# A change to a kernel

A Trainium2 kernel in raw Bass. Each change is traced through the code before it is run; then its result is given, and at the end why.

## The inputs

From the reference program:

~~~python
kernel_name = 'mk_xattn_ffn_d1_seqx_r4_475a6a'
~~~

The reference program's inputs, by name, type and shape:

~~~text
x: float32 [2, 512, 512]
ctx_2048: float32 [2, 1024, 512]
L0_xattn_q_w: float32 [512, 512]
L0_xattn_q_b: float32 [512]
L0_xattn_k_w: float32 [512, 512]
L0_xattn_k_b: float32 [512]
L0_xattn_v_w: float32 [512, 512]
L0_xattn_v_b: float32 [512]
L0_xattn_k_img_w: float32 [512, 512]
L0_xattn_k_img_b: float32 [512]
L0_xattn_v_img_w: float32 [512, 512]
L0_xattn_v_img_b: float32 [512]
L0_xattn_o_w: float32 [512, 512]
L0_xattn_o_b: float32 [512]
L0_xattn_norm_q_w: float32 [512]
L0_xattn_norm_k_w: float32 [512]
L0_xattn_norm_k_img_w: float32 [512]
L0_ffn_in_gamma: float32 [512]
L0_ffn_in_beta: float32 [512]
L0_ffn_agg_w: float32 [512, 512]
L0_ffn_agg_b: float32 [512]
L0_ffn_pn_gamma: float32 [512]
L0_ffn_pn_beta: float32 [512]
L0_ffn_d1_w: float32 [512, 2048]
L0_ffn_d1_b: float32 [2048]
L0_ffn_d2_w: float32 [2048, 512]
L0_ffn_d2_b: float32 [512]
L0_ffn_bc_w: float32 [512, 512]
L0_ffn_bc_b: float32 [512]
L0_ffn_gate_w: float32 [512, 512]
L0_ffn_gate_b: float32 [512]
L0_ffn_out_gamma: float32 [512]
L0_ffn_out_beta: float32 [512]
~~~

## The kernel

This version passes the check below. Parts that the changes do not touch are left out, as marked.

~~~python
from contextlib import ExitStack
import numpy as np
import concourse.bass as bass
from concourse import mybir
F32 = mybir.dt.float32
F32R = mybir.dt.float32r
ALU = mybir.AluOpType
ACT = mybir.ActivationFunctionType
AX = mybir.AxisListType
P = 128
D = 512
KC = D // P
NB = 2
TOK = 512
KEYS = 1024
IMG = 257
IMG_CHUNK = IMG // P
NH = 16
HD = D // NH
HPG = P // HD
NG = NH // HPG
QH = TOK // 2
NU = 2 * NB * NG
CH = KEYS // P
PAIRS = 6
NP = 4
ORDER = (3, 4, 5, 6, 7, 2, 0, 1)
N_ADDED = 5
HALF_1_DONE = 1 + max(ORDER.index(c) for c in range(4, 8))
NX = 4
XS = 6
FOLDED = range(0, 7)
LATE_AT = (33, 38, 43, 48, 53, 58, 62, 68)
MIX_DVE = (7,)
LAST = 7
BIAS_LATE = (1, 1, 1, 5, 2)
STAT_LATE = (0, 0, 2, 2, 0)
MIX_LATE = (0, 0, 2, 2, 2)
F_AT = (110, 114, 117, 120, 124)
LEAD = 4
PAIRED = range(0, 8)
HID = 2048
K_STEPS = 4
O_AT = ((38, 40), (67, 66), (101, 102))
EPS_LN = 1e-5
EPS = 1e-6
SCALE = 1.0 / float(np.sqrt(np.float32(HD)))
COLS = ['L0_xattn_q_b', 'L0_xattn_k_b', 'L0_xattn_k_img_b', 'L0_xattn_norm_q_w', 'L0_xattn_norm_k_w',
        'L0_xattn_norm_k_img_w', 'L0_xattn_v_b', 'L0_xattn_v_img_b', 'L0_ffn_in_gamma', 'L0_ffn_in_beta',
        'L0_ffn_pn_gamma', 'L0_ffn_pn_beta']
QB, KB, KIB, NQ, NK, NKI, VB, VIB, ING, INB, PNG, PNB = range(len(COLS))
ROWS = ['L0_xattn_o_b', 'L0_ffn_gate_b', 'L0_ffn_out_gamma', 'L0_ffn_out_beta']
R_O, R_GATE, R_OG, R_OB = range(4)
TAIL = [('f_norm', 5), ('f_stat2', 2), ('weigh', NU - 1), ('f_out', 2), ('f_mix', 3), ('f_bias', 3), ('f_bias', 4), ('f_gate', 4, 0), ('f_gate', 4, 1),
        ('f_stat2', 3), ('f_out', 3), ('f_exp', 4), ('f_sig', 4), ('f_mix', 4), ('f_bias', 5),
        ('o', 3, 0), ('x_stat', 6), ('x_norm', 6), ('f_bias', 6), ('f_turn', 5), ('o', 3, 1), ('f_turn', 6), ('x_stat', 7), ('x_norm', 7), ('f_bias', 7), ('f_stat2', 4),
        ('f_gate', 5, 0), ('f_gate', 5, 1), ('f_exp', 5), ('f_sig', 5), ('f_mix', 5), ('f_out', 4), ('f_turn', 7),
        ('f_gate', 6, 0), ('f_gate', 6, 1), ('f_exp', 6), ('f_sig', 6), ('f_mix', 6), ('f_gate', 7, 0), ('f_stat2', 5),
        ('f_gate', 7, 1), ('f_exp', 7), ('f_out', 5), ('f_sig', 7), ('f_stat2', 6), ('f_mix', 7), ('f_stat2', 7),
        ('f_out', 6), ('f_out', 7)]
def make_plan():
    plan = []
    add = lambda *e: plan.append(e)
    def proj(tile, ocs=range(KC)):
        kind = TILES[tile]
        for oc in ocs:
            for piece in range(2 if kind[0] == 'k' and kind[2] == 0 else 1):
                add('proj', tile, oc, piece)
    def v(b, chunks):
        for c in chunks:
            if c == IMG_CHUNK:
                add('vimg', b)
                add('vstore', b, c)
            add('v', b, c)
            add('vstore', b, c if c < IMG_CHUNK else c + 1)
    split = lambda name: add('split', SPLIT_OF[name])
    for kc in range(KC):
        add('split', 2 * kc)
        add('split', 2 * kc + 1)
        add('k01', kc)
    add('consts')
    split('c00')
    split('wki')
    proj(0)
    for oc in range(KC):
        add('proj', 1, oc, 1)
    split('wvi')
    add('proj', 1, 0, 0)
    add('proj', 1, 1, 0)
    split('wv')
    add('sumsq', 0)
    add('proj', 1, 2, 0)
    add('proj', 1, 3, 0)
    add('xstat', 1)
    add('xnorm', 1)
    for c in range(4):
        v(0, (c,))
        add('norm', 0, c)
        if c == 1:
            split('wq')
        if c == 1:
            add('sumsq', 1)
    v(0, (4,))
    add('xstat', 0)
    add('norm', 1, 0)
    v(0, (5,))
    for n in range(4):
        add('xT', 1, n)
    add('norm', 1, 1)
    v(0, (6,))
    add('xnorm', 0)
    add('norm', 1, 2)
    v(0, (7,))
    add('norm', 1, 3)
    proj(2, (0, 1, 2))
    for n in range(4):
        add('xT', 0, n)
    proj(2, (3,))
    add('load_k', 0, 1)
    add('load_k', 0, 0)
    split('c10')
    proj(3, (0,))
    add('sumsq', 2)
    proj(3, (1,))
    add('norm', 2, 0)
    add('load_q', 0)
    proj(3, (2,))
    add('norm', 2, 1)
    proj(3, (3,))
    add('late_ctx')
    add('norm', 2, 2)
    add('norm', 2, 3)
    proj(4, (0,))
    add('sumsq', 3)
    add('norm', 3, 0)
    proj(4, (1,))
    split('c11a')
    split('c11b')
    proj(4, (2,))
    add('norm', 3, 1)
    proj(4, (3,))
    add('norm', 3, 2)
    add('norm', 3, 3)
    add('load_k', 1, 1)
    add('load_k', 1, 0)
    add('load_q', 1)
    for oc in range(KC):
        proj(5, (oc,))
        if oc == 2:
            add('sumsq', 4)
        if oc == 3:
            add('norm', 4, 0)
        add('S1', oc)
    before = {0: (('norm', 4, 1),), 1: (('sumsq', 5), ('norm', 4, 2)), 2: (('norm', 4, 3), ('norm', 5, 0)),
              3: (('norm', 5, 1), ('norm', 5, 2), ('load_v', 0)), 4: (('norm', 5, 3),), 5: (('load_k', 2, 1), ('load', 2)), 6: (('load_v', 1),)}
    for c in range(CH):
        v(1, (c,))
        for e in before.get(c, ()):
            add(*e)
        add('S1', KC + c)
        if c == 3:
            add('maxes', 0)
        if c == 5:
            add('shift', 0)
        if c == 6:
            add('spread', 0)
    ahead = 8 + LEAD
    extra, post = {}, {}
    def at(step, *e):
        extra.setdefault(step, []).append(e)
        if e[0] == 'ch_stat':
            post.setdefault(step, []).append(('ch_rstd', e[1]))
    def behind(step, *e):
        post.setdefault(step, []).append(e)
    def summed(step, *e):
        behind(step, *e)
        behind(step, 'ch_stat', e[1] + 3)
        at(step + 1, 'ch_rstd', e[1] + 3)
    at(67, 'ch_row')
    at(69, 'ch_stat', 0)
    at(70, 'ch_ln', 0)
    at(70, 'ch_stat', 1)
    at(71, 'ch_ln', 1)
    at(72, 'ch_turn', 0)
    for k in range(K_STEPS):
        s = 8 * (9 + k)
        if k == 0:
            behind(s + 1, 'ch_agg', 0)
            at(s + 2, 'ch_gather')
            at(s + 2, 'ch_stat', 2)
        behind(s + 2, 'ch_ln', 2 + k)
        at(s + 3, 'ch_copy', 2 + k)
        at(s + 4, 'ch_turn', 1 + k)
        for kc in range(KC):
            at(s + 5, 'ch_d1', k, kc)
        at(s + 6, 'ch_gelu', k)
        at(s + 7, 'ch_hT', k)
        for m in range(KC):
            at(s + 8, 'ch_d2', k, m)
        if k < K_STEPS - 1:
            summed(s + 9, 'ch_sum', k)
        else:
            behind(s + 9, 'ch_sum', k)
            behind(s + 9, 'ch_copy', 3 + k)
    s = 8 * (9 + K_STEPS) + 2
    behind(s, 'ch_turn', 1 + K_STEPS)
    behind(s + 1, 'ch_bc')
    s += 4
    at(s, 'ch_spread', 0)
    at(s + 1, 'ch_spread', 1)
    at(s, 'res2')
    at(s, 'f_terms')
    for f in range(5):
        s = F_AT[f]
        for n, e in ((1, ('f_norm', f)), (2, ('f_turn', f)), (3, ('f_gate', f, 0)), (4, ('f_gate', f, 1)),
                     (5, ('f_exp', f)), (6, ('f_sig', f)), (6 + MIX_LATE[f], ('f_mix', f)), (BIAS_LATE[f], ('f_bias', f)), (8 + STAT_LATE[f], ('f_stat2', f)), (9 + STAT_LATE[f], ('f_out', f))):
            if s + n < 8 * NU - 1:
                older = extra.setdefault(s + n, [])
                older.insert(1 if e == ('f_gate', f, 1) and older[:1] == [('f_gate', f, 0)] else 0, e)
    for k in range(3):
        for n in range(2):
            if (k, n) == (2, 0):
                behind(O_AT[k][n], 'o', k, n)
            else:
                extra.setdefault(O_AT[k][n], []).insert(0, ('o', k, n))
    assert max(extra) < 8 * NU
    values = 0
    def loads(r):
        if r % 8 == 5 and r // 8 + 3 < NU:
            add('load_k', r // 8 + 3, 1)
        if r % 8 == 0 and r > 0 and r // 8 + 2 < NU:
            add('load', r // 8 + 2)
        if r % 8 == 1 and r // 8 + 1 < NU and r > 8:
            add('load_v', r // 8 + 1)
    def value_products(end):
        nonlocal values
        while values < end:
            add('PV', values)
            values += 1
            if values % 8 == 0:
                u = values // 8 - 1
                if u not in FOLDED or values // 8 in PAIRED:
                    add('sums', u)
                add('attn', u)
                if u not in FOLDED and values // 8 not in PAIRED:
                    add('attn_log', u)
                    add('attn_exp', u)
# ... lines 248 to 258 left out
    def maxima(t):
        if t % 8 == 0 and t // 8 <= NU:
            add('maxes', t // 8 - 1)
        if t < 8 * NU:
            add('S1', t)
    r = 0
    while r < 8 * NU + 2:
# ... lines 266 to 293 left out
        value_products(min(r, 8 * NU))
        if r % 8 == 1 and r // 8 - 1 in FOLDED:
            add('sums', r // 8 - 1)
            add('attn_log', r // 8 - 1)
        if r % 8 == 2 and r // 8 - 1 in FOLDED:
            add('attn_exp', r // 8 - 1)
        if t % 8 == 0 and t // 8 <= NU:
            add('maxes', t // 8 - 1)
        fillers(r)
        if r % 8 == (3 if r // 8 - 1 in FOLDED else 1) and 8 < r < 8 * NU:
            add('weigh', r // 8 - 1)
        if t < 8 * NU:
# ... lines 306 to 313 left out
TILES = [('k', 0, 1), ('k', 0, 0), ('q', 1), ('q', 0), ('k', 1, 0), ('k', 1, 1)]
TILE_TOKENS = (0, 1, 1, 0, 1, 0)
PIECES = [(n, kc) for kc in range(KC) for n in ('c01', 'wk')]
SPLITS = [n for n, kc in PIECES] + ['c00', 'wki', 'wvi', 'wv', 'wq', 'c10', 'c11a', 'c11b']
SPLIT_OF = {n: i for i, n in enumerate(SPLITS)}
W0 = 1
WARM = 14
JOBS = {'xT': 'dve', 'proj': 'act', 'sumsq': 'act', 'v': 'act', 'vimg': 'act', 'shift': 'shift', 'o': 'dve',
        'ch_turn': 'dve', 'ch_agg': 'act', 'ch_d1': 'dve', 'ch_hT': 'act', 'ch_d2': 'act', 'ch_sum': 'act',
        'ch_bc': 'dve', 'ch_spread': 'dve', 'f_turn': 'act', 'f_gate': 'dve'}
PV_BANK = 3
SUM_BANK = 6
SHARED_BANK = 7
def build(nc, T, out):
# ... lines 328 to 340 left out
    for n, e in enumerate(jobs):
        if e[0] == 'ch_d1' or e[0] == 'ch_turn' and 1 <= e[1] <= K_STEPS:
            bank_of[n] = SUM_BANK
    tile_bank = {n: n % 3 for n in range(2 * (8 + LEAD))}
# ... lines 345 to 350 left out
    def take(banks, who):
        bank = next(b for b in free if b in banks)
        free.remove(bank)
        free.append(bank)
        was, user[bank] = user[bank], who
        return bank, was
# ... lines 357 to 367 left out
    def adds_before(u):
        return sum(N_ADDED - 1 + (v in FOLDED) for v in range(u))
    def emptied(n):
        eng = JOBS[jobs[n][0]]
        return eng, sum(JOBS[e[0]] == eng for e in jobs[:n + 1])
    def raw_row_job(i):
        return job_at[('ch_agg', 0) if i == 2 else ('ch_sum', i - 3)]
    def before_in_bank(bank, n):
        return max((m for m in range(n) if bank_of[m] == bank), default=None)
    def pieces(tile):
        kind = TILES[tile]
        if kind[0] == 'q':
            return [('wq', 0, 512, 0, 512, QB, None)]
        if kind[2] == 1:
            return [('wk', 0, 512, 0, 512, KB, NK)]
        return [('wki', 0, IMG + 1, 0, IMG, KIB, NKI), ('wk', IMG - 1, 512, IMG, 512, KB, NK)]
    def order_of(tile):
        return (1, 0) if tile == 1 else range(len(pieces(tile)))
    def unit(u):
        k = u // NG
        return 1 - k // NB, k % NB, u % NG
    def pair_slot(u, j):
        n = 2 * u + j // 2
        return n % PAIRS, j % 2, n // PAIRS
    ctx = ExitStack()
    with ctx:
        base = (nc.sbuf_base + 63) // 64 * 64
        KB_ = 1024
        def sb(name, shape, dt, off):
            return nc.alloc_sbuf_tensor_at(name, shape, dt, offset=base + int(off))
# ... lines 398 to 468 left out
        def residual(f):
            return x2s[:, f, :] if f < XS else x2e[:, f - XS, :]
        psum = ctx.enter_context(nc.psum_tensor("psum", [P, 8, 512], F32))
        score2 = psum[:, 4:6, :].rearrange("p b n -> p (b n)")
        kscr = nc.dram_tensor("kscr", (2, NB, D, KEYS), F32).ap()
        iscr = nc.dram_tensor("iscr", (4 * HPG, HPG, KEYS), F32).ap()
        qscr = nc.dram_tensor("qscr", (2, 2, D, NB * QH), F32).ap()
        vscr = nc.dram_tensor("vscr", (NB, CH + 1, P, D), F32).ap()
        def sem(name):
            return ctx.enter_context(nc.semaphore(name))
# ... lines 479 to 516 left out
        attn_mult = sem("attn_mult")
        attn_done = sem("attn_done")
        act_order = sem("act_order")
        dve_order = sem("dve_order")
# ... lines 521 to 533 left out
        ch_norm = sem("ch_norm")
# ... lines 535 to 550 left out
        def stores_of(tiles):
            return 16 * (4 * tiles // 2)
        def v_stores(slot, chunks):
            return 16 * ((chunks - slot + 3) // 4)
        n_const, n_rows = 2, 1 + 3 + 4 + 2
        tok_of = {('k', 0, 0): 'c00', ('k', 0, 1): 'c01', ('k', 1, 0): 'c10', ('k', 1, 1): 'c11b'}
        def last_job(test):
            return max(n for n, e in enumerate(jobs) if test(e))
# ... lines 559 to 573 left out
        def ctx_of(name):
            c0 = int(name[1]) * KEYS + int(name[2]) * 512
            return T['ctxT'].rearrange("(k p) n -> p k n", p=P)[:, :, c0:c0 + 512]
        def mixes(f):
            return sum(m not in MIX_DVE for m in range(f + 1))
        def x2n_of(f):
            return (x2n_done, f + 1) if f < XS else (x2n_last, f - XS + 1)
# ... lines 581 to 584 left out
            def load_w(name):
                sp.dma_start(w_in[name][:], T[name].rearrange("(k p) n -> p k n", p=P)).then_inc(in_loaded[name], 16)
            def load_c(name):
                sp.dma_start(c_in[name][:], ctx_of(name)).then_inc(in_loaded[name], 16)
            def load_x(h):
                for b in range(NB):
                    sp.dma_start(xin[:, 4 * h + 2 * b:4 * h + 2 * b + 2, :], x_t[:, b, 2 * h:2 * h + 2, :]).then_inc(x_loaded[h], 16)
# ... lines 592 to 608 left out
            def norm(tile, oc):
                kind = TILES[tile]
                n = KC * tile + oc
                if kind[0] == 'q':
                    dst = qscr[:, kind[1], oc * P:(oc + 1) * P, :]
                else:
                    dst = kscr[:, kind[1], oc * P:(oc + 1) * P, 512 * kind[2]:512 * kind[2] + 512]
                sp.wait_ge(norm_done, n + 1)
                sp.dma_start(dst.rearrange("s p n -> p s n"), hl[:, n % 2].bitcast(F32)).then_inc(hl_stored[n % 2], 16)
            def vstore(b, c):
                i = (CH + 1) * b + c
                n = job_at[('vimg', b)] if c == IMG_CHUNK else job_at[('v', b, c - (c > IMG_CHUNK))]
                sp.wait_ge(emptied_by['act'], emptied(n)[1])
                sp.dma_start(vscr[b, c], vbuf[:, i % 4, :]).then_inc(v_stored[i % 4], 16)
# ... lines 623 to 664 left out
            def load(u):
                load_q(u)
                load_k(u, 0)
# ... lines 668 to 689 left out
                    sp.wait_ge(pv_done, 8 * (u - 1))
                sp.dma_start(vring[:, u % 2], vscr[b, :, :, P * g:P * (g + 1)].rearrange("c p n -> p c n")).then_inc(v_loaded[u % 2], 16)
            def ch_row():
                sp.wait_ge(emptied_by['dve'], emptied(job_at[('o', 1, 1)])[1])
                sp.wait_ge(chx_zero, 1)
                for b in range(NB):
                    sp.dma_start(chx[b:b + 1, :], x2s[P - 1:P, 2 * b + 1, :]).then_inc(row_loaded, 16)
            def f_out(f):
                h, b, _ = unit(NG * (f // 2))
                sp.wait_ge(out_ready, f + 1)
                sp.dma_start(out.rearrange("b (q p) d -> b q p d", p=P)[b, 2 * h + f % 2], residual(f))\
                  .then_inc(out_stored, 16)
            steps = {'norm': norm, 'vstore': vstore, 'load_k': load_k, 'load_q': load_q, 'load': load, 'load_v': load_v, 'phase2': phase2,
                     'ch_row': ch_row, 'f_out': f_out}
            for e in plan:
                if e[0] in steps:
                    steps[e[0]](*e[1:])
            sp.wait_ge(out_stored, 16 * 8)
        @block.tensor
        def _(pe):
            def open_bank(n):
                kind, m = job_after.get(n, ('job', before_in_bank(bank_of[n], n)))
                if kind == 'tile':
                    pe.wait_ge(max_done, m + 1)
                elif m is not None:
                    eng, count = emptied(m)
                    pe.wait_ge(emptied_by[eng], count)
                return psum[:, bank_of[n], :]
            def xT(h, n):
                job = job_at[('xT', h, n)]
                ps = open_bank(job)
                if (h, n) == (1, 0):
                    pe.wait_ge(const_loaded, 16 * n_const)
                pe.wait_ge(xn_done, 4 * (1 - h) + n + 1)
                for kc in range(KC):
                    mm = pe.transpose(ps[:, kc * P:(kc + 1) * P], xin[:, 4 * h + n, kc * P:(kc + 1) * P], ident[:, :])
                mm.then_inc(job_done, 1)
            def three_passes(ps, left, right):
                for kc in range(KC):
                    for a, b in ((0, 0), (0, 1), (1, 0)):
                        mm = pe.matmul(ps, left(a, kc), right(b, kc), start=(kc == 0 and a + b == 0), stop=(kc == KC - 1 and a == 1))
                return mm
            pe.wait_ge(warm_ready, 1)
            for n in range(WARM):
                pe.matmul(psum[:, 7, :], hl[:, 0, 0, 0:P], hl[:, 0, 0, :], start=True, stop=True)
            def k01(kc):
                if kc == 0:
                    for (a, b), (ready, count) in zip(((0, 0), (0, 1), (1, 0)), ((w0_hi, 1), (lo_done, 1), (lo_done, 2))):
                        if a + b == 0:
                            pe.wait_ge(hi_done, 1)
                        pe.wait_ge(ready, count)
                        for oc in range(KC):
                            pe.matmul(psum[:, bank_of[job_at[('proj', 0, oc, 0)]], :], w_parts['wk'][:, a, 0, oc * P:(oc + 1) * P],
                                      token_parts[0][:, b, 0, :], start=(a + b == 0), stop=False)
                    return
                pe.wait_ge(lo_done, 2 * kc + 2)
                for oc in range(KC):
                    job = job_at[('proj', 0, oc, 0)]
                    for a, b in ((0, 0), (0, 1), (1, 0)):
                        mm = pe.matmul(psum[:, bank_of[job], :], w_parts['wk'][:, a, kc, oc * P:(oc + 1) * P],
                                       token_parts[0][:, b, kc, :], start=False, stop=(kc == KC - 1 and a == 1))
                    if kc == KC - 1:
                        mm.then_inc(job_done, 1)
            def proj(tile, oc, piece):
                if tile == 0:
                    return
                kind = TILES[tile]
                w, c0, c1 = pieces(tile)[piece][:3]
                job = job_at[('proj', tile, oc, piece)]
                ps = open_bank(job)
                if oc == 0 and tile == 1:
                    pe.wait_ge(lo_done, SPLIT_OF['c00' if piece == 1 else 'wki'] + 1)
                elif oc == 0 and piece == 0:
                    if kind[0] == 'q':
                        pe.wait_ge(emptied_by['dve'], emptied(job_at[('xT', kind[1], 3)])[1])
                        pe.wait_ge(lo_done, SPLIT_OF['wq'] + 1)
                    else:
                        pe.wait_ge(lo_done, max(SPLIT_OF[tok_of[kind]], SPLIT_OF['wki']) + 1)
                x = token_parts[TILE_TOKENS[tile]]
                wt = w_parts[w]
                three_passes(ps[:, 0:c1 - c0], lambda a, kc: wt[:, a, kc, oc * P:(oc + 1) * P],
                             lambda a, kc: x[:, a, kc, c0:c1]).then_inc(job_done, 1)
            def sumsq(tile):
                ps = open_bank(job_at[('sumsq', tile)])
                if tile == 0:
                    pe.wait_ge(ones_ready, 1)
                pe.wait_ge(sumsq_added, (KC - 1) * (tile + 1))
                pe.matmul(ps, inv_d[:, :].to_broadcast([P, P]), ssum[:, :], start=True, stop=True).then_inc(job_done, 1)
            def v_job(job, b, c, w):
                ps = open_bank(job)
                pe.wait_ge(lo_done, SPLIT_OF[w] + 1)
                pe.wait_ge(lo_done, SPLIT_OF[tok_of['k', b, c // 4]] + 1)
                x = token_parts[1 - c // 4]
                wt = w_parts[w]
                t0 = (c % 4) * P
                three_passes(ps, lambda a, kc: x[:, a, kc, t0:t0 + P], lambda a, kc: wt[:, a, kc, :]).then_inc(job_done, 1)
            def v(b, c):
                v_job(job_at[('v', b, c)], b, c, 'wvi' if c < IMG_CHUNK else 'wv')
            def vimg(b):
                v_job(job_at[('vimg', b)], b, IMG_CHUNK, 'wvi')
            def bank_before_attention(bank):
                eng, count = emptied(before_in_bank(bank, last_v + 1))
                pe.wait_ge(emptied_by[eng], count)
            def S1(t):
                u, s = t // 8, t % 8
                half, j = 1 - s // 4, s % 4
                slot, jj, rnd = pair_slot(u, j)
                if s == 0:
                    pe.wait_ge(q_loaded[u % 3], 48 * (u // 3 + 1))
                if j == 0:
                    pe.wait_ge(k_loaded[half][u % 3], 48 * (u // 3 + 1))
                for qt in range(2):
                    n = 2 * t + qt
                    if n < 3:
                        bank_before_attention(n)
                    elif tile_after[n][0] == 'tile':
                        pe.wait_ge(max_done, tile_after[n][1] + 1)
                    else:
                        eng, count = emptied(tile_after[n][1])
                        pe.wait_ge(emptied_by[eng], count)
                    pe.matmul(psum[:, tile_bank[n], :], qst[0:96, slot, jj, qt * P:(qt + 1) * P],
                              kst[0:96, slot, jj, half * 512:(half + 1) * 512], start=True, stop=True).then_inc(s1_done, 1)
            def S2(r):
                u, c = r // 8, r % 8
                if r == 0:
                    bank_before_attention(4)
                    bank_before_attention(5)
                if c == 0 and u < 3:
                    pe.wait_ge(ind_placed[u], 16)
                if c == 0:
                    pe.wait_ge(shift_written, u + 1)
                k0 = ORDER[c] * P
                for j in range(HPG):
                    slot, jj, _ = pair_slot(u, j)
                    if r > 0 and j % 2 == 0:
                        pe.wait_ge(exp2_done, 2 * r - 1 + j // 2)
                    mm = pe.matmul(score2[:, j * QH:(j + 1) * QH], kst[0:96 + 4 * HPG, slot, jj, k0:k0 + P],
                                   qst[0:96 + 4 * HPG, slot, jj, :], start=True, stop=True)
                    if j % 2 == 1:
                        mm.then_inc(s2_done, 1)
            def PV(r):
                u, c = r // 8, r % 8
                if c == 0:
                    pe.wait_ge(v_loaded[u % 2], 16 * (u // 2 + 1))
                    if u == 0:
                        bank_before_attention(PV_BANK)
                        bank_before_attention(SUM_BANK)
                    else:
                        pe.wait_ge(pv_emptied, u)
                pe.wait_ge(exp2_done, 2 * (r + 1))
                k = ORDER[c]
                for vc, st in ((k + 1, 1),) if k > IMG_CHUNK else ((3, 1), (2, 0)) if k == IMG_CHUNK else ((k, 0),):
                    for j in range(HPG):
                        mm = pe.matmul(psum[32 * j:32 * j + 32, PV_BANK, st * QH:(st + 1) * QH], vring[:, u % 2, vc, 32 * j:32 * j + 32],
                                       prob[:, r % NP, j * QH:(j + 1) * QH], start=(vc in (ORDER[0] + 1, 2)), stop=(vc in (3, ORDER[-1])))
                def add_sum(kind, source, st, first, last):
                    for j in range(HPG):
                        mm = pe.matmul(psum[32 * j:32 * j + 32, SUM_BANK, st * QH:(st + 1) * QH], ones[:, kind, :],
                                       source[:, j * QH:(j + 1) * QH], start=first, stop=last)
                    return mm
                if c == N_ADDED:
                    if u > 0:
                        pe.wait_ge(attn_done, u)
                    if 9 <= u < 9 + K_STEPS:
                        pe.wait_ge(gelu_in, u - 8)
                    mm = add_sum(2, prob[:, r % NP, :], 1, True, False)
                elif c == N_ADDED + 1:
                    pe.wait_ge(added_done, adds_before(u) + N_ADDED - 1)
                    add_sum(0, added, 1, False, True)
                    mm = add_sum(1, prob[:, (r - 1) % NP, :], 0, True, False)
                    if u not in FOLDED:
                        mm = add_sum(0, prob[:, r % NP, :], 0, False, False)
                elif c == N_ADDED + 2 and u not in FOLDED:
                    mm = add_sum(0, prob[:, r % NP, :], 0, False, True)
                mm.then_inc(pv_done, 1)
            def sums(u):
                if u in FOLDED:
                    pe.wait_ge(added_done, adds_before(u + 1))
                    for j in range(HPG):
                        mm = pe.matmul(psum[32 * j:32 * j + 32, SUM_BANK, 0:QH], ones[:, 0, :],
                                       (pair0, pair1)[j // 2][:, j % 2 * QH:(j % 2 + 1) * QH], start=False, stop=True)
                    mm.then_inc(sums_done, 1)
            def shift(u):
                ps = open_bank(job_at[('shift', u)])
                pe.wait_ge(negm_done, u + 1)
                for qt in range(2):
                    mm = pe.matmul(ps[0:96 + 4 * HPG, qt * P:(qt + 1) * P], negm[:, qt], identr[:, :], start=True, stop=True)
                mm.then_inc(job_done, 1)
            def o(k, n):
                ps = open_bank(job_at[('o', k, n)])
                pe.wait_ge(attn_done, NG * (k + 1))
                if k == 0:
                    pe.wait_ge(wo_loaded, 16)
                elif n == 0 and k >= 2:
                    pe.wait_ge(w_loaded, 16 * (2 * k - 2))
                for g in range(NG):
                    mm = pe.matmul(ps, attT[:, g, n * P:(n + 1) * P], wbuf[:, g, :], start=(g == 0), stop=(g == NG - 1))
                mm.then_inc(job_done, 1)
            def ch_turn(i):
                ps = open_bank(job_at[('ch_turn', i)])
                src = chx
                if i == 1 + K_STEPS:
                    pe.wait_ge(emptied_by['act'], emptied(job_at[('ch_sum', K_STEPS - 1)])[1])
                    src = th
                else:
                    pe.wait_ge(ch_norm, i + 2)
                for kc in range(KC):
                    mm = pe.transpose(ps[:, kc * 32:(kc + 1) * 32], src[:, kc * P:(kc + 1) * P], ident[0:32, 0:32])
                mm.then_inc(job_done, 1)
            def thin(ps, w):
                for kc in range(KC):
                    for j in range(4):
                        mm = pe.matmul(ps[32 * j:32 * j + 32, 0:P], tT[:, kc, :], w[:, kc, j * P:(j + 1) * P],
                                       start=(kc == 0), stop=(kc == KC - 1))
                return mm
            def ch_agg(_):
                ps = open_bank(job_at[('ch_agg', 0)])
                pe.wait_ge(w_loaded, 16)
                for j in range(4):
                    pe.matmul(ps[32 * j:32 * j + 32, 0:P], sel[32:64, :], chrow[32:64, j * P:(j + 1) * P], start=True, stop=False)
                for kc in range(KC):
                    for j in range(4):
                        mm = pe.matmul(ps[32 * j:32 * j + 32, 0:P], tT[:, kc, :], wbuf[:, kc, j * P:(j + 1) * P],
                                       start=False, stop=(kc == KC - 1))
                mm.then_inc(job_done, 1)
            def ch_d1(k, kc):
                ps = psum[:, SUM_BANK, :]
                if kc == 0:
                    open_bank(job_at[('ch_d1', k, KC - 1)])
                    pe.wait_ge(attn_done, 9 + k)
                    pe.wait_ge(emptied_by['dve'], emptied(job_at[('ch_turn', 1 + k)])[1])
                    if k == 0:
                        pe.wait_ge(late_loaded['d1'], 64)
                for j in range(4):
                    mm = pe.matmul(ps[32 * j:32 * j + 32, :], tT[:, kc, :], d1[:, kc, 512 * j:512 * (j + 1)],
                                   start=(kc == 0), stop=(kc == KC - 1))
                if kc == KC - 1:
                    mm.then_inc(job_done, 1)
            def ch_hT(k):
                ps = open_bank(job_at[('ch_hT', k)])
                pe.wait_ge(gelu_done, k + 1)
                for m in range(4):
                    mm = pe.transpose(ps[:, m * P:(m + 1) * P], hb[:, m * P:(m + 1) * P], ident[:, :])
                mm.then_inc(job_done, 1)
            def ch_d2(k, j):
                ps = psum[:, SHARED_BANK, :]
                if j == 0:
                    open_bank(job_at[('ch_d2', k, KC - 1)])
                    pe.wait_ge(emptied_by['act'], emptied(job_at[('ch_hT', k)])[1])
                    if k == 0:
                        pe.wait_ge(late_loaded['d2'], 64)
                for m in range(4):
                    mm = pe.matmul(ps[32 * m:32 * m + 32, :], hT[:, m, 32 * j:32 * j + 32], d2[:, 4 * j + m, :],
                                   start=(j == 0), stop=(j == 3))
                if j == KC - 1:
                    mm.then_inc(job_done, 1)
            def ch_sum(k):
                ps = open_bank(job_at[('ch_sum', k)])
                pe.wait_ge(emptied_by['act'], emptied(job_at[('ch_d2', k, KC - 1)])[1])
                pe.wait_ge(rows_loaded, 16 * n_rows)
                pe.matmul(ps[0:32, :], sel[:, :], hb[:, :], start=True, stop=True).then_inc(job_done, 1)
            def ch_bc():
                ps = open_bank(job_at[('ch_bc',)])
                pe.wait_ge(w_loaded, 16 * 3)
                thin(ps, wbuf).then_inc(job_done, 1)
            def ch_spread(b):
                ps = open_bank(job_at[('ch_spread', b)])
                pe.wait_ge(emptied_by['dve'], emptied(job_at[('ch_bc',)])[1])
                pe.matmul(ps, ident[0:32, b:b + 1].to_broadcast([32, P]), chx[:, :], start=True, stop=True).then_inc(job_done, 1)
            def f_turn(f):
                ps = open_bank(job_at[('f_turn', f)])
                pe.wait_ge(*x2n_of(f))
                for kc in range(KC):
                    mm = pe.transpose(ps[:, kc * P:(kc + 1) * P], x2n[:, f % NX, kc * P:(kc + 1) * P], ident[:, :])
                mm.then_inc(job_done, 1)
            def f_gate(f, half):
                if f == LAST:
                    ps = open_bank(job_at[('f_gate', f, half)])
                    if half == 0:
                        pe.wait_ge(emptied_by['act'], emptied(job_at[('f_turn', f)])[1])
                    for kc in range(KC):
                        mm = pe.matmul(ps[:, 0:QH], xTt[:, f % 2, kc, :], wg[:, kc, half * QH:(half + 1) * QH], start=(kc == 0), stop=(kc == KC - 1))
                    mm.then_inc(job_done, 1)
                    return
                ps = psum[:, bank_of[job_at[('f_gate', f, 1)]], :]
                if half == 0:
                    open_bank(job_at[('f_gate', f, 1)])
                    pe.wait_ge(emptied_by['act'], emptied(job_at[('f_turn', f)])[1])
                    if f == 0:
                        pe.wait_ge(late_loaded['wg'], 16)
                for kc in (2 * half, 2 * half + 1):
                    mm = pe.matmul(ps, xTt[:, f % 2, kc, :], wg[:, kc, :], start=(kc == 0), stop=(kc == KC - 1))
                if half == 1:
                    mm.then_inc(job_done, 1)
            steps = {'k01': k01, 'xT': xT, 'proj': proj, 'sumsq': sumsq, 'v': v, 'vimg': vimg, 'S1': S1, 'S2': S2, 'PV': PV,
                     'sums': sums, 'shift': shift, 'o': o, 'ch_turn': ch_turn, 'ch_agg': ch_agg, 'ch_d1': ch_d1, 'ch_hT': ch_hT,
                     'ch_d2': ch_d2, 'ch_sum': ch_sum, 'ch_bc': ch_bc, 'ch_spread': ch_spread, 'f_turn': f_turn,
                     'f_gate': f_gate}
            for e in plan:
                if e[0] in steps:
                    steps[e[0]](*e[1:])
        @block.scalar
        def _(act):
            for kc in range(KC):
                act.dma_start(w_in['wk'][:, kc, :], T['wk'][kc * P:(kc + 1) * P, :]).then_inc(piece_loaded[2 * kc + 1], 16)
            def late_ctx():
                act.wait_ge(job_done, last_q[0] + 1)
                for name, kc in (('c11a', slice(0, 2)), ('c11b', slice(2, 4))):
                    act.dma_start(c_in['c11'][:, kc, :], ctx_of('c11')[:, kc, :]).then_inc(in_loaded[name], 16)
            links = [0]
            def link(ins):
                links[0] += 1
                ins.then_inc(act_order, 1)
                act.wait_ge(act_order, links[0])
            def rstd(dst, var, eps):
                link(act.activation(dst, var, ACT.Ln, bias=eps))
                return act.activation(dst, dst, ACT.Exp, scale=-0.5)
            def split(i):
                src, hi, _, loaded = split_parts(i)
                if i == W0:
                    return
                act.wait_ge(loaded, 16)
                if SPLITS[i] == 'c10':
                    act.wait_ge(job_done, last_q[1] + 1)
                act.activation(hi, src, ACT.Copy).then_inc(hi_done, 1)
            def xstat(h):
                act.wait_ge(x_mean, 2 - h)
                rstd(rs[:, 4 * h:4 * h + 4], mv[:, 4 * h:4 * h + 4, 1], epsln[:, 0:1]).then_inc(x_rstd, 1)
            def xT(h, n):
                job = job_at[('xT', h, n)]
                act.wait_ge(job_done, job + 1)
                src = psum[:, bank_of[job], :].rearrange("p (k n) -> p k n", k=KC)
                act.wait_ge(job_done, job_at[('v', 0, CH - 1 if h == 0 else 3)] + 1)
                act.copy(token_parts[h][:, 0, :, n * P:(n + 1) * P], src).then_inc(xhi_done, 1)
            def proj(tile, oc, piece):
                _, c0, _, k0, k1, bias, _ = pieces(tile)[piece]
                job = job_at[('proj', tile, oc, piece)]
                if piece == order_of(tile)[0]:
                    if tile >= 1:
                        act.wait_ge(sumsq_added, (KC - 1) * (tile - 1) + max(oc, 1))
                    elif oc == 0:
                        act.wait_ge(const_loaded, 16 * n_const)
                if tile >= 2 and piece == 0:
                    act.wait_ge(norm_done, KC * (tile - 2) + oc + 1)
                act.wait_ge(job_done, job + 1)
                src = psum[:, bank_of[job], k0 - c0:k1 - c0]
                b = colp[:, bias, oc:oc + 1]
                act.activation(raw4[:, tile % 2, oc, k0:k1], src, ACT.Identity, bias=b)
                act.activation(sq4[:, oc, k0:k1], src, ACT.Square, bias=b).then_inc(emptied_by['act'], 1)
            def sumsq(tile):
                job = job_at[('sumsq', tile)]
                if tile >= 2:
                    act.wait_ge(norm_done, KC * (tile - 1))
                act.wait_ge(job_done, job + 1)
                r = rt[:, tile % 2, :]
                n = emptied(job)[1]
                act.activation(r, psum[:, bank_of[job], :], ACT.Ln, bias=epsf[:, 0:1]).then_inc(emptied_by['act'], 1)
                act.wait_ge(emptied_by['act'], n)
                act.activation(r, r, ACT.Exp, scale=-0.5).then_inc(rms_done, 1)
            def fill_vbuf(i, job, scale):
                if i >= 4:
                    act.wait_ge(v_stored[i % 4], 16 * (i // 4))
                act.wait_ge(job_done, job + 1)
                act.activation(vbuf[:, i % 4, :], psum[:, bank_of[job], :], ACT.Copy, scale=scale).then_inc(emptied_by['act'], 1)
            def v(b, c):
                fill_vbuf((CH + 1) * b + c + (c >= IMG_CHUNK), job_at[('v', b, c)], mask[:, 1:2] if c == IMG_CHUNK else 1.0)
            def vimg(b):
                fill_vbuf((CH + 1) * b + IMG_CHUNK, job_at[('vimg', b)], mask[:, 0:1])
            def S2(r):
                if r >= NP:
                    u, c = (r - NP) // 8, (r - NP) % 8
                    act.wait_ge(pv_done, r - NP + 1 + (c == N_ADDED))
                    if c < N_ADDED:
                        act.wait_ge(added_done, adds_before(u) + max(c, 1))
                    elif c > N_ADDED and u in FOLDED:
                        act.wait_ge(added_done, adds_before(u + 1))
                for n in range(2):
                    part = slice(512 * n, 512 * (n + 1))
                    act.wait_ge(s2_done, 2 * r + n + 1)
                    act.activation(prob[:, r % NP, part], score2[:, part], ACT.Exp).then_inc(exp2_done, 1)
            def attn(u):
                act.wait_ge(pv_done, 8 * (u + 1))
                if u > 0:
                    act.wait_ge(attn_done, u)
                act.copy(pvc[:].rearrange("p s n -> p (s n)"), psum[:, PV_BANK, :]).then_inc(pv_emptied, 1)
            def attn_log(u):
                if u in FOLDED:
                    act.wait_ge(sums_done, sum(v in FOLDED for v in range(u + 1)))
                sums = psum[:, SUM_BANK, :]
                act.activation(sums, sums, ACT.Ln).then_inc(sum_logged, 1)
            def attn_exp(u):
                sums = psum[:, SUM_BANK, :]
                act.wait_ge(sum_logged, u + 1)
                act.activation(sums, sums, ACT.Exp, scale=-1.0).then_inc(rsum_done, 1)
            def spread(u):
                slot = pair_slot(u, 0)[0]
                job = job_at[('shift', u)]
                rows_of = slice(96, 96 + 4 * HPG)
                act.wait_ge(job_done, job + 1)
                act.copy(qst[rows_of, slot:slot + 2].rearrange("p a b n -> p (a b) n"),
                         psum[rows_of, bank_of[job], 0:QH].rearrange("p (o n) -> p o n", o=1).to_broadcast([4 * HPG, 4, QH])).then_inc(shift_written, 1)
            def ch_rstd_of(i):
                act.wait_ge(ch_stats, i + 1)
                rstd(crs[0:32, :], cmv[0:32, 1:2], (epsln if i == 0 else epsf)[0:32, 0:1]).then_inc(ch_rstd, 1)
            def ch_gather():
                job = job_at[('ch_agg', 0)]
                act.wait_ge(job_done, job + 1)
                for j in range(1, 4):
                    ins = act.copy(psum[0:32, bank_of[job], j * P:(j + 1) * P], psum[32 * j:32 * j + 32, bank_of[job], 0:P])
                ins.then_inc(agg_raw, 1)
            def ch_copy(i):
                act.wait_ge(ch_summed, K_STEPS) if i == 2 + K_STEPS else act.wait_ge(ch_norm, i + 1)
                act.copy(th[:, :], psum[0:32, bank_of[raw_row_job(i)], :]).then_inc(emptied_by['act'], 1)
            def ch_hT(k):
                job = job_at[('ch_hT', k)]
                act.wait_ge(job_done, job + 1)
                act.copy(hT[:].rearrange("p k n -> p (k n)"), psum[:, bank_of[job], :]).then_inc(emptied_by['act'], 1)
            def ch_d2(k, j):
                if j < KC - 1:
                    return
                job = job_at[('ch_d2', k, KC - 1)]
                act.wait_ge(job_done, job + 1)
                act.copy(hb[:, :], psum[:, bank_of[job], :]).then_inc(emptied_by['act'], 1)
            def ch_gelu(k):
                act.wait_ge(gelu_in, k + 1)
                act.activation(hb[:, :], hb[:, :], ACT.Gelu).then_inc(gelu_done, 1)
                act.preload_act_table_set("natural_log_exp_and_others")
            def f_terms():
                act.wait_ge(x2_stats, XS)
                rstd(xterms[:, 0, 0:XS], mv[:, 0:XS, 1], epsln[:, 0:1]).then_inc(x2_rstd, 1)
            def x_stat(f):
                act.wait_ge(x2_stats, f + 1)
                rstd(xterms[:, 0, f:f + 1], mv[:, f, 1:2], epsln[:, 0:1]).then_inc(x2_rstd, 1)
            def f_norm(f):
                act.wait_ge(x2_terms, 1)
                if f >= NX:
                    act.wait_ge(mix_done, mixes(f - NX))
                act.activation(x2n[:, f % NX, :], residual(f), ACT.Identity, bias=xterms[:, 1, f:f + 1], scale=xterms[:, 0, f:f + 1])\
                   .then_inc(x2n_done, 1)
            def f_turn(f):
                job = job_at[('f_turn', f)]
                act.wait_ge(job_done, job + 1)
                act.copy(xTt[:, f % 2].rearrange("p k n -> p (k n)"), psum[:, bank_of[job], :]).then_inc(emptied_by['act'], 1)
            def last_sig(half):
                job = job_at[('f_gate', LAST, half)]
                z = psum[:, bank_of[job], 0:QH]
                act.wait_ge(emptied_by['dve'], emptied(job)[1])
                link(act.activation(z, z, ACT.Exp, scale=-1.0))
                link(act.activation(z, z, ACT.Ln, bias=1.0))
                act.activation(z, z, ACT.Exp, scale=-1.0).then_inc(gate_done, 1)
            def f_exp(f):
                if f == LAST:
                    last_sig(0)
                    return
                z = zt[:, f % NX, :]
                act.wait_ge(emptied_by['dve'], emptied(job_at[('f_gate', f, 1)])[1])
                act.activation(z, z, ACT.Exp, scale=-1.0).then_inc(z_exp, 1)
            def f_sig(f):
                if f == LAST:
                    last_sig(1)
                    return
                z = zt[:, f % NX, :]
                act.wait_ge(z_exp, f + 1)
                link(act.activation(z, z, ACT.Ln, bias=1.0))
                act.activation(z, z, ACT.Exp, scale=-1.0).then_inc(gate_done, 1)
            def f_stat2(f):
                act.wait_ge(f_stats, f + 1)
                rstd(frs[:, f % 2:f % 2 + 1], fmv[:, f % 2, 1:2], epsf[:, 0:1]).then_inc(f_rstd, 1)
# ... lines 1158 to 1167 left out
        def _(dve):
            links = [0]
            def link(ins):
                links[0] += 1
                ins.then_inc(dve_order, 1)
                dve.wait_ge(dve_order, links[0])
# ... lines 1174 to 1188 left out
            def consts():
                dve.wait_ge(const_loaded, 16 * n_const)
                dve.tensor_copy(identr[:, :], ident[:, :])
                dve.tensor_scalar(qw[:, :], colp[:, NQ, :], SCALE, None, ALU.mult)
                dve.tensor_tensor(vbias[:, :], colp[:, VB, :], colp[:, VIB, :], ALU.add).then_inc(qw_ready, 1)
            def stats(src, st, mean_var):
                link(dve.bn_stats(st, src))
                return dve.bn_aggr(mean_var, st)
# ... lines 1197 to 1207 left out
            def xstat(h):
                dve.wait_ge(x_loaded[h], 32)
                for n in range(4):
                    dve.bn_stats(bst[:, 4 * h + n, :], xin[:, 4 * h + n, :]).then_inc(dve_order, 1)
                links[0] += 4
                dve.wait_ge(dve_order, links[0])
                for n in range(4):
                    ins = dve.bn_aggr(mv[:, 4 * h + n, :], bst[:, 4 * h + n, :])
                ins.then_inc(x_mean, 1)
            def xnorm(h):
                dve.wait_ge(x_mean, 2 - h)
                dve.wait_ge(x_rstd, 2 - h)
                for n in range(4):
                    i = 4 * h + n
                    dve.tensor_scalar(xin[:, i, :], xin[:, i, :], mv[:, i, 0:1], rs[:, i:i + 1], ALU.subtract, ALU.mult)\
                       .then_inc(xn_done, 1)
            def xT(h, n):
                job = job_at[('xT', h, n)]
                dve.wait_ge(xhi_done, 4 * (1 - h) + n + 1)
                src = psum[:, bank_of[job], :].rearrange("p (k n) -> p k n", k=KC)
                dst = token_parts[h]
                cols = slice(n * P, (n + 1) * P)
                dve.tensor_tensor(dst[:, 1, :, cols], src, dst[:, 0, :, cols], ALU.subtract).then_inc(emptied_by['dve'], 1)
# ... lines 1231 to 1267 left out
            def weigh(u):
# ... lines 1269 to 1277 left out
                dve.scalar_tensor_tensor(attT[:, g, :], first, vbias[:, g:g + 1], pvc[:, 1, :], ALU.add, ALU.add)\
                   .then_inc(attn_done, 1)
            def o(k, n):
                job = job_at[('o', k, n)]
                f = 2 * k + n
                dve.wait_ge(res_ready, f + 1)
                dve.wait_ge(job_done, job + 1)
                dve.tensor_tensor(residual(f), psum[:, bank_of[job], :], residual(f), ALU.add).then_inc(emptied_by['dve'], 1)
                dve.wait_ge(emptied_by['dve'], emptied(job)[1])
                stats(residual(f), bst[:, f, :], mv[:, f, :]).then_inc(x2_stats, 1)
            def ch_stat(i):
                if i == 0:
                    dve.wait_ge(row_loaded, 32)
                elif i == 1:
                    dve.wait_ge(ch_norm, 1)
                elif i == 2:
                    dve.wait_ge(agg_raw, 1)
                stats(chx[:, :] if i < 2 else raw_row(i), cst[0:32, :], cmv[0:32, :]).then_inc(ch_stats, 1)
            def raw_row(i):
                return psum[0:32, bank_of[raw_row_job(i)], :]
            def ch_ln(i):
                dve.wait_ge(ch_stats, i + 1)
                dve.wait_ge(ch_rstd, i + 1)
                dve.tensor_scalar(chx[:, :], chx[:, :] if i < 2 else raw_row(i), cmv[0:32, 0:1], crs[0:32, 0:1], ALU.subtract, ALU.mult)\
                   .then_inc(ch_norm, 1)
            def ch_turn(i):
                job = job_at[('ch_turn', i)]
                dve.wait_ge(job_done, job + 1)
                for kc in range(KC):
                    src = psum[:, bank_of[job], kc * 32:(kc + 1) * 32]
                    if i == 1 + K_STEPS:
                        ins = dve.tensor_copy(tT[:, kc, :], src)
                    else:
                        ga, be = (ING, INB) if i == 0 else (PNG, PNB)
                        ins = dve.tensor_scalar(tT[:, kc, :], src, colp[:, ga, kc:kc + 1], colp[:, be, kc:kc + 1], ALU.mult, ALU.add)
                ins.then_inc(emptied_by['dve'], 1)
            def gather(dst, bank, row):
                for j in range(4):
                    cols = slice(j * P, (j + 1) * P)
                    ins = dve.tensor_tensor(dst[:, cols], psum[32 * j:32 * j + 32, bank, 0:P], chrow[row:row + 32, cols], ALU.add)
                return ins
            def ch_d1(k, kc):
                if kc < KC - 1:
                    return
                job = job_at[('ch_d1', k, KC - 1)]
                dve.wait_ge(job_done, job + 1)
                dve.tensor_tensor(hb[:, :], psum[:, bank_of[job], :], d1b[:, :], ALU.add).then_inc(gelu_in, 1)
                dve.wait_ge(gelu_in, k + 1)
                dve.engine_nop().then_inc(emptied_by['dve'], 1)
            def ch_sum(k):
                job = job_at[('ch_sum', k)]
                dve.wait_ge(tb_ready, k + 1)
                dve.wait_ge(job_done, job + 1)
                dve.tensor_tensor(raw_row(3 + k), raw_row(3 + k), th[:, :], ALU.add).then_inc(ch_summed, 1)
                dve.wait_ge(ch_summed, k + 1)
            def ch_bc():
                job = job_at[('ch_bc',)]
                dve.wait_ge(job_done, job + 1)
                gather(chx, bank_of[job], 64).then_inc(emptied_by['dve'], 1)
            def ch_spread(b):
                job = job_at[('ch_spread', b)]
                dve.wait_ge(job_done, job + 1)
                dve.tensor_copy((bcb0, bcb1)[b][:, :], psum[:, bank_of[job], :]).then_inc(emptied_by['dve'], 1)
            def f_terms():
                tiles = slice(0, XS)
                dve.wait_ge(x2_rstd, 1)
                dve.scalar_tensor_tensor(xterms[:, 1, tiles], mv[:, tiles, 0], -1.0, xterms[:, 0, tiles], ALU.mult, ALU.mult).then_inc(x2_terms, 1)
# ... lines 1345 to 1362 left out
            def x_norm(f):
                dve.wait_ge(x2_rstd, f - XS + 2)
                if f - NX not in MIX_DVE:
                    dve.wait_ge(mix_done, mixes(f - NX))
                dve.tensor_scalar(x2n[:, f % NX, :], residual(f), mv[:, f, 0:1], xterms[:, 0, f:f + 1], ALU.subtract, ALU.mult)\
                   .then_inc(x2n_last, 1)
# ... lines 1369 to 1386 left out
            def f_stat2(f):
                if f not in MIX_DVE:
                    dve.wait_ge(mix_done, mixes(f))
                stats(zt[:, f % NX, :], fst[:, f % 2, :], fmv[:, f % 2, :]).then_inc(f_stats, 1)
            def f_out(f):
                z = zt[:, f % NX, :]
                dve.wait_ge(f_stats, f + 1)
                link(dve.scalar_tensor_tensor(z, z, fmv[:, f % 2, 0:1], rows[:, R_OG, :], ALU.subtract, ALU.mult))
                dve.wait_ge(f_rstd, f + 1)
                dve.wait_ge(x2b_ready, f + 1)
                dve.scalar_tensor_tensor(residual(f), z, frs[:, f % 2:f % 2 + 1], residual(f), ALU.mult, ALU.add).then_inc(out_ready, 1)
# ... lines 1398 to 1406 left out
        def _(pool):
            links = [0]
            def link(ins):
                links[0] += 1
                ins.then_inc(pool_order, 1)
                pool.wait_ge(pool_order, links[0])
# ... lines 1413 to 1416 left out
            def sumsq(tile):
                for oc in range(1, KC):
                    pool.wait_ge(emptied_by['act'], emptied(job_at[('proj', tile, oc, order_of(tile)[-1])])[1])
                    if oc == 1 and tile >= 1:
                        pool.wait_ge(job_done, job_at[('sumsq', tile - 1)] + 1)
                    first = sq4[:, 0, :] if oc == 1 else ssum[:, :]
                    pool.tensor_tensor(ssum[:, :], first, sq4[:, oc, :], ALU.add).then_inc(sumsq_added, 1)
                    if oc < KC - 1:
                        pool.wait_ge(sumsq_added, (KC - 1) * tile + oc)
            def load_res(f):
                h, b, _ = unit(NG * (f // 2))
                pool.dma_start(residual(f), T['x'][b, (2 * h + f % 2) * P:(2 * h + f % 2 + 1) * P, :]).then_inc(res2_loaded, 16)
            def add_o_bias(f):
                pool.tensor_tensor(residual(f), residual(f), rows[:, R_O, :], ALU.add).then_inc(res_ready, 1)
            def ch_hT(k):
                if k == K_STEPS - 1:
                    pool.wait_ge(job_done, job_at[('ch_d1', k, KC - 1)] + 1)
                    for f in range(XS, 8):
                        load_res(f)
            def ch_sum(k):
                if k == K_STEPS - 1:
                    pool.wait_ge(job_done, job_at[('ch_d2', k, KC - 1)] + 1)
                    pool.dma_start(wg[:], T['wg'].rearrange("(k p) n -> p k n", p=P)).then_inc(late_loaded['wg'], 16)
            def res2():
                load_w(4)
                pool.wait_ge(res2_loaded, 16 * (8 - XS))
                for f in range(XS, 8):
                    add_o_bias(f)
            def load_w(i):
                name, reader = (None, ('agg', ('o', 1, 0)), ('wo', ('ch_agg', 0)), ('bc', ('o', 2, 1)), ('wo', ('ch_bc',)))[i]
                pool.wait_ge(job_done, job_at[reader] + 1)
                pool.dma_start(wbuf[:], T[name].rearrange("(k p) n -> p k n", p=P)).then_inc(w_loaded, 16)
            def o(k, n):
                if (k, n) == (1, 0):
                    load_w(1)
                elif (k, n) == (2, 1):
                    load_w(3)
            def PV(r):
                u, c = r // 8, r % 8
                if c == N_ADDED + 2 and u in FOLDED:
                    pool.wait_ge(exp2_done, 2 * (r + 1))
                    if u > 0:
                        pool.wait_ge(sums_done, sum(v in FOLDED for v in range(u)))
                    else:
                        for st in range(4):
# ... lines 1462 to 1478 left out
            def bias(f):
                if f == 0:
                    pool.wait_ge(res_loaded, 16 * XS)
                    pool.wait_ge(rows_loaded, 16 * n_rows)
                add_o_bias(f)
# ... lines 1484 to 1495 left out
            def ch_d1(k, kc):
                if kc > 0:
                    return
                pool.wait_ge(emptied_by['act'], emptied(raw_row_job(2 + k))[1])
                pool.tensor_tensor(th[:, :], th[:, :], chrow[0:32, :], ALU.add).then_inc(tb_ready, 1)
            def ch_ln(i):
                if i == 2:
                    load_w(2)
            def f_bias(f):
                pool.wait_ge(*x2n_of(f))
                pool.tensor_tensor(residual(f), residual(f), rows[:, R_OB, :], ALU.add).then_inc(x2b_ready, 1)
# ... lines 1507 to 1521 left out
def kernel(**inputs):
# ... lines 1523 to 1531 left out
    host = {
# ... lines 1533 to 1542 left out
        'ident': eye, 'ind': ind, 'sel': np.tile(eye[:32, :32], (4, 1)),
# ... lines 1544 to 1546 left out
    T = {n: nc.dram_tensor(n, a.shape, F32, kind="ExternalInput").ap() for n, a in arrays.items()}
    out = nc.dram_tensor("out", (NB, TOK, D), F32, kind="ExternalOutput").ap()
# ... lines 1549 to 1552 left out
~~~

## The check

Each version is built for the chip and then run in the instruction-level simulator with its race detector on. The run must end, and the outputs must be finite and agree with the reference within bounds. A version can fail by a data race, a semaphore race, a deadlock, NaN or inf, wrong values, a read of memory that it has not written, or a refusal by the build. The simulator fills memory that was never written with NaN and refuses most reads of bytes that still belong to an earlier tile.

## Change 1, to the kernel above

~~~diff
--- before.py
+++ after.py
@@ -29,7 +29,7 @@
 HALF_1_DONE = 1 + max(ORDER.index(c) for c in range(4, 8))
 NX = 4
 XS = 6
-FOLDED = range(0, 7)
+FOLDED = (0, 1, 2, 3, 4, 5, 6, 8, 9, 10, 11)
 LATE_AT = (33, 38, 43, 48, 53, 58, 62, 68)
 MIX_DVE = (7,)
 LAST = 7
@@ -887,6 +887,8 @@
                 mm.then_inc(job_done, 1)
             def ch_turn(i):
                 ps = open_bank(job_at[('ch_turn', i)])
+                if 1 <= i <= K_STEPS and i + 7 in FOLDED:
+                    pe.wait_ge(attn_done, i + 8)
                 src = chx
                 if i == 1 + K_STEPS:
                     pe.wait_ge(emptied_by['act'], emptied(job_at[('ch_sum', K_STEPS - 1)])[1])
~~~

### Trace

1. Hunk 1 extends `FOLDED` from units 0-6 to 0-6 and 8-11. It touches plan placement of `sums`, `attn_log`, `attn_exp` and `weigh`, the counts `added_done` and `sums_done`, buffers `pair0`/`pair1`, and bank 6. Hunk 2 adds `pe.wait_ge(attn_done, i + 8)` in `ch_turn` for i = 1..4, as i+7 = 8..11 are all folded.

2. Plan, u = 8. At r=72 `value_products` emits PV(71) and `attn(8)`. 9 is not in `PAIRED`, so `u not in FOLDED or ...` is false and no sums go there. At r=73 come PV(72), `sums(8)` and `attn_log(8)`; at r=74 `attn_exp(8)`; at r=75 `weigh(8)` after the fillers. Could a step appear twice? Only if the omitted branch emits it too; units 9-12 are outside `PAIRED`, and the printed conditions give each once. Unit 11 gets sums at r=97 and weigh at r=99. Unit 7 stays unfolded with weigh at r=65.

3. Counts. `adds_before(8)` = 7·5+4 = 39; `adds_before(9)` = 44; `adds_before(12)` = 59. Pool at PV(71) waits `exp2_done` 144 and `sums_done` 7, both met earlier. For unit 11 it waits `sums_done` 10. `attn_log(8)` waits 8 and `attn_log(11)` waits 11. PE supplies one increment per folded unit, so these match. Pool's add lines are partly left out; the fold's are guarded by the same `u in FOLDED` expression.

4. Can a prob slot be overwritten early? S2(74) reuses the slot of chunk 6 of unit 8: `act.wait_ge(added_done, adds_before(u + 1))`, 44. The fold's inputs need only exponentials through chunk 7, S2(71). No cycle, and the fold reads are covered.

5. Bank 6 bits. Chunk 6 opens columns 0:256 with start=True after the other half has received its last sum. `sums(8)` continues with start=False. As the Trainium skill's PSUM page states, a start would clear bits over the bank's written quadrants, so any intervening start would spoil it. PV(71) and PV(72) write bank 3 only; `ch_turn(1)` comes at step 76 and `ch_d1(0)` at step 77, after sums. For k=3, sums(11) is at 97 and `ch_turn(4)` at 100. The partial sum survives.

6. Does `ch_turn` overwrite sums still being read? Formerly weigh at s+1 preceded `ch_ln(2+k)` at s+2 on DVE, whose `ch_norm` PE waits on. Now weigh is at s+3, after it, so that chain no longer covers the reader. The new wait asks `attn_done` 9 for i=1 and 12 for i=4, exactly the increment of weigh(8) and weigh(11). The transpose is held behind the last reader; ACT's log and exponential precede it through `rsum_done`, presuming the hidden part of `weigh` waits as it must already.

7. Could the new wait hang? For k=0, weigh(8) needs ACT at r=74, which needs PE sums at r=73, which needs Pool at PV(71). PE issues those sums before ch_turn at 76. DVE's `ch_ln(2)` at 74 needs `ch_rstd` from ACT; nothing there needs ch_turn(1). ACT `ch_copy(2)` at 75 needs `ch_norm` 3, from step 74. Pool's `load_w(2)` follows PV(71) and waits for ch_agg from step 73. No cycle. In the last trip, ch_turn(4) at 100 waits for weigh(11) at 99.

8. Other users of `attn_done`. `o(2,0)` after step 101 waits 12, produced at 99. `o(1,0)` at 67 waits 8, from unfolded unit 7 at 65. PV chunk 5 of unit 9 waits 9, from step 75. `attn(9)` waits 9 before replacing `pvc`. `ch_d1(0)` waits 9, already passed. All are ahead.

9. Do `pair0`/`pair1` remain private after unit 7? Their addresses are in omitted allocation lines. Their new last read is sums(11) at 97; `bcb0`/`bcb1` are first written at 110, so an alias with those would be harmless in time. A reuse by `hb`, `th` or late weights would corrupt data or race; no printed line shows such a reuse or excludes it. Pool's reuse between units is held by `sums_done`.

10. Job numbering and `bank_of`: sums, logs and weigh are absent from `JOBS`, so moving them leaves the relative order of jobs unchanged and every `emptied` count intact.

11. Weighing: counts, plan order and the PSUM handoff close. The riskiest printed access is the `ch_turn` transpose into bank 6 over the reciprocal sums, closed by `pe.wait_ge(attn_done, i + 8)`. The residual risk is hidden memory overlap of the pair buffers. A pass is forecast.

Verdict before the run: it passes the check (chance of passing: 68 in 100).

### Result

The version passed the check.

## Why change 1 passed

A near version failed with a data race:

~~~text
PsumBankConflict: PSUM bank conflict (core 0): PE WRITE(psum) and the earlier DVE READ(psum) both use PSUM bank 6, partitions 0-31, and nothing orders them: the earlier instruction is DVE instruction #539 and engine PE is only synchronized with DVE instructions through #537.
Prior Instruction I-6516 : DVE TensorTensor out=[dt.float32@pvc_104_set+256:[[512, 128], [1, 256]]] in=[dt.float32@pvc_104_set+256:[[512, 128], [1, 256]], dt.float32@psum_set+3328:[[4096, 128], [1, 256]]] op=AluOpType.mult  update:S[attn_mult]++1
[cut]
~~~

From that version to this one:

~~~diff
--- before.py
+++ after.py
@@ -30,5 +30,5 @@
 NX = 4
 XS = 6
-FOLDED = (0, 1, 2, 3, 4, 5, 6, 9)
+FOLDED = (0, 1, 2, 3, 4, 5, 6, 8, 9, 10, 11)
 LATE_AT = (33, 38, 43, 48, 53, 58, 62, 68)
 MIX_DVE = (7,)
@@ -888,4 +888,6 @@
             def ch_turn(i):
                 ps = open_bank(job_at[('ch_turn', i)])
+                if 1 <= i <= K_STEPS and i + 7 in FOLDED:
+                    pe.wait_ge(attn_done, i + 8)
                 src = chx
                 if i == 1 + K_STEPS:
~~~

The fragile place is bank 6, `SUM_BANK`. For a folded unit `weigh` moves from step s+1 to s+3. `ch_ln(2 + k)` stays at s+2, so the `ch_norm` that `ch_turn` waits for no longer stands behind `weigh` on DVE. For unit 9 (k = 1, s = 80) the order is `ch_ln(3)` at 82, `weigh(9)` at 83, `ch_turn(2)` at 84. The line that keeps it right is `pe.wait_ge(attn_done, i + 8)`: 10 for i = 2, the increment of `weigh(9)`, and 9 to 12 over the four turns.

The near version had 9 in `FOLDED` and no such wait. Its message names a DVE multiply, #539, that updates `attn_mult` and reads `psum_set+3328`, which is bank 6 from column 256 (3328 = 6·512 + 256). PE was synchronized only through #537. The PE write is not named; likely it is the transpose of `ch_turn(2)`. In the base kernel unit 9 was unfolded, so its `weigh` at 81 came before `ch_ln(3)` on DVE, and `ch_norm` covered it.

The deciding rule is in the message: PE may not write a bank that DVE still reads unless something orders them. The Trainium skill's PSUM page gives the same hazard for the chip.

The trace in hindsight. The forecast was right. Step 6 decided it: it found that `ch_ln` at s+2 no longer follows `weigh` and that the new wait replaces that cover. Recounted: `adds_before` 39, 44 and 59; `sums_done` waits 7, 8, 10 and 11; `attn_done` 9 and 12; steps 76, 100 and 110.

Several steps leaned on left-out lines: step 3 on the Pool adds, step 6 on the hidden part of `weigh`, step 9 on the addresses of `pair0`/`pair1`, and step 10 on `fillers` and the bank assignment. The pass settles in the simulator the doubt of step 9 over pair buffers and the cycle asked about in step 7.

To carry over. When a change moves the last reader of a shared PSUM bank later in the plan, check whether the next writer's wait was met only by an instruction that used to follow that reader on the same engine. If it was, the writer needs something else that orders it behind the reader, such as a wait on the reader's own completion count.
